# A change to a kernel

A Trainium2 kernel in Tile. Each change is traced through the code before it is run; then its result is given, and at the end why.

## The inputs

The reference program's inputs, by name, type and shape:

~~~text
x: float32 [4, 512, 512]
ctx_2048: float32 [4, 512, 512]
mask_Bx1xS2_ff0: float32 [4, 1, 512]
L0_attn_W_in: float32 [512, 1536]
L0_attn_b_in: float32 [1536]
L0_attn_W_out: float32 [512, 512]
L0_attn_b_out: float32 [512]
L0_attn_gamma: float32 [512]
L0_attn_beta: float32 [512]
L0_ffn_W_q: float32 [512, 128]
L0_ffn_keys: float32 [2, 64, 64]
L0_ffn_down_embed: float32 [1024, 512]
L0_ffn_up_embed: float32 [1024, 512]
L0_ffn_gate_w: float32 [512, 2048]
L0_ffn_up_w: float32 [512, 2048]
L0_ffn_down_w: float32 [2048, 512]
~~~

## The kernel

This version passes the check below. Lines that stand in the diff are not repeated here, as marked.

~~~python
from contextlib import ExitStack
import numpy as np
import concourse.bass as bass
import concourse.tile as tile
from concourse import mybir
from concourse.masks import make_identity
from concourse._compat import with_exitstack
F32 = mybir.dt.float32
FPR = mybir.dt.float32r
BF = mybir.dt.bfloat16
I32 = mybir.dt.int32
U32 = mybir.dt.uint32
AF = mybir.ActivationFunctionType
ALU = mybir.AluOpType
AX = mybir.AxisListType
TC = dict(schedule_with_timeline_sim=True)
B, S, D = 4, 512, 512
P = 128
NT = S // P
KC = D // P
FF = 2048
NPAIR = FF // 256
NKEY = 64
TOPK = 8
# ... lines 25 to 31 stand in the diff
def kernel_body(
    ctx: ExitStack,
    tc: tile.TileContext,
    x: bass.AP,
    ctx_in: bass.AP,
    mask: bass.AP,
    w_in: bass.AP,
    b_in: bass.AP,
    w_out: bass.AP,
    b_out: bass.AP,
    gamma: bass.AP,
    beta: bass.AP,
    w_q: bass.AP,
    keys: bass.AP,
    table: bass.AP,
    gate_w: bass.AP,
    up_w: bass.AP,
    down_w: bass.AP,
    trig: bass.AP,
    out: bass.AP,
):
    nc = tc.nc
    ve, sc, gp, pe = nc.vector, nc.scalar, nc.gpsimd, nc.tensor
    def pool(name, bufs, **kw):
        return ctx.enter_context(tc.tile_pool(name=name, bufs=bufs, **kw))
    const = pool("const", 1)
    xp = pool("xp", 1)
    wm = pool("wm", 12)
    ot = pool("ot", 11)
    raw = pool("raw", 2)
    xtp = pool("xtp", 4)
    xh = pool("xh", 4)
# ... lines 64 to 70 stand in the diff
    psA = pool("psA", 4, space=bass.MemoryType.PSUM)
    psB = pool("psB", 2, space=bass.MemoryType.PSUM)
    psC = pool("psC", 2, space=bass.MemoryType.PSUM)
    cnt = [0]
    def T(pl, shape, dt=F32, tag="t"):
        cnt[0] += 1
        import sys
        fr = sys._getframe(1)
        if fr.f_code.co_name in ("acc",):
            fr = fr.f_back
        loc = fr.f_locals
        lab = fr.f_code.co_name + "".join(f"_{k}{loc[k]}" for k in ("b", "p", "t", "f", "c", "kc", "pr") if isinstance(loc.get(k), int))
        return pl.tile(shape, dt, tag=tag, name=f"{lab}_{tag}{cnt[0]}")
    def acc(pl):
        return T(pl, [P, 512])
    X = [[T(xp, [P, D], F32, f"x{b}_{t}") for t in range(NT)] for b in range(B)]
    def load_x(b):
        for t in range(NT):
            nc.sync.dma_start(X[b][t], x[b, t * P : (t + 1) * P, :])
    w_in_r = w_in.rearrange("(k p) f -> p k f", p=P)
    w_out_r = w_out.rearrange("(h k p) f -> h p k f", h=2, p=P)
    def split(dst_hi, dst_lo, src, lo_eng):
        h = sc.copy(dst_hi, src)
        lo_eng.tensor_tensor(dst_lo, src, f32(dst_hi), ALU.subtract)
        return h
    load_x(0)
    in_raw = {}
    def load_in(c):
        r = T(ot, [P, KC, 256])
        nc.sync.dma_start(r, w_in_r[:, :, c * 256 : (c + 1) * 256])
        in_raw[c] = r
    load_in(2)
    gcol = T(const, [P, KC], F32, "gcol")
    bcol = T(const, [P, KC], F32, "bcol")
    qcol = T(const, [P, 12], F32, "qcol")
    with nc.allow_non_contiguous_dma(reason="small columns"):
        nc.scalar.dma_start(gcol, gamma.rearrange("(k p) -> p k", p=P))
        nc.scalar.dma_start(bcol, beta.rearrange("(k p) -> p k", p=P))
        nc.scalar.dma_start(qcol, b_in.rearrange("(k p) -> p k", p=P))
    load_in(3)
    load_in(4)
    load_in(5)
    load_x(1)
    trg = T(ot, [P, 2, S])
    nc.sync.dma_start(trg, trig.rearrange("p (c s) -> p c s", c=2))
    load_in(0)
# ... lines 117 to 122 stand in the diff
    ident = T(const, [P, P], F32, "ident")
    make_identity(nc, ident)
    identb = T(const, [P, P], BF, "identb")
    gp.tensor_copy(identb, ident)
    mhalf = T(const, [P, 8], F32, "mhalf")
    gp.memset(mhalf, -0.5)
    ones = T(const, [P, P], F32, "ones")
    gp.memset(ones, 1.0)
    iota8 = T(const, [P, TOPK], F32, "iota8")
    for m in range(TOPK):
        gp.memset(iota8[:, m : m + 1], float(m))
    amx = T(const, [P, B * NT], F32, "amx")
    amc = T(const, [P, 2 * B], F32, "amc")
    sc_col = T(const, [P, 8], F32, "sccol")
    WI = {}
    def split_in(c, eng):
        h, l = T(wm, [P, KC, 256], FPR), T(wm, [P, KC, 256], FPR)
        split(h, l, in_raw[c], eng)
        WI[c] = (h, l)
    def w_in_chunk(c):
        h, l = WI[c // 2]
        cs = slice((c % 2) * P, (c % 2 + 1) * P)
        return [(h[:, k, cs], l[:, k, cs]) for k in range(KC)]
    oh, ol = [None] * KC, [None] * KC
    gates = {}
    def gate(inst, key):
        if key in gates:
            tc.add_manual_dep(
                getattr(inst, "ins", inst),
                gates[key],
                mybir.DependencyInfo(mybir.DependencyClass.NoSync, mybir.DependencyReason.DATA),
                reason="slots",
            )
    def mark(inst, key):
        gates[key] = getattr(inst, "ins", inst).name
    def load_wout():
        for h2 in range(2):
            r = T(raw, [P, 2, 512])
            nc.sync.dma_start(r, w_out_r[h2])
            h, l = T(ot, [P, 2, 512], FPR), T(ot, [P, 2, 512], FPR)
            gate(split(h, l, r, gp), "kv1")
            for j in range(2):
                oh[2 * h2 + j] = h[:, j, :]
                ol[2 * h2 + j] = l[:, j, :]
    def mm3(ps, triples, start=True, stop=True):
        n = len(triples)
        last = None
        for i, (lh, ll, rh, rl) in enumerate(triples):
            pe.matmul(ps, lh, rh, start=start and i == 0, stop=False)
            pe.matmul(ps, lh, rl, start=False, stop=False)
            last = pe.matmul(ps, ll, rh, start=False, stop=stop and i == n - 1)
        return last
    def stats(mv, src):
        st = T(sm, [P, 6], F32, "st")
        ve.bn_stats(st, src)
        ve.bn_aggr(mv, st)
    def rstd(rs, var, n):
# ... lines 180 to 222 stand in the diff
        xn = ln_state[b][2]
        ps = acc(psC)
        for t in range(NT):
            pe.transpose(ps[:, t * P : (t + 1) * P], xn[t][:, kc * P : (kc + 1) * P], ident)
        v = T(vp, [P, S])
        sc.activation(v, ps, AF.Identity, bias=bcol[:, kc : kc + 1], scale=gcol[:, kc : kc + 1])
        sc.copy(XTh[b][:, kc, :], v)
        ve.tensor_tensor(XTl[b][:, kc, :], v, f32(XTh[b][:, kc, :]), ALU.subtract)
    KV = {}
    def kv_chunk(b, w, c):
        ps = acc(psA)
        ch = 4 * (w + 1) + c
        wc = w_in_chunk(ch)
        last = mm3(
            ps, [(wc[k][0], wc[k][1], XTh[b][:, k, :], XTl[b][:, k, :]) for k in range(KC)]
        )
        if c % 2 == 0:
            KV[b, w, c // 2] = T(ot, [P, 2, S])
        bias = qcol[:, ch : ch + 1]
        last = sc.activation(KV[b, w, c // 2][:, c % 2, :], ps, AF.Identity, bias=bias)
        q = T(yt, [P, S])
        sc.activation(q, ps, AF.Square, bias=bias)
        if c == 0:
            KV[b, w] = q
        else:
# ... lines 248 to 254 stand in the diff
                pe.matmul(
                    pss[:, w * NT + t : w * NT + t + 1],
                    KV[b, w][:, t * P : (t + 1) * P],
                    ones[:, 0:1],
                    start=True,
                    stop=True,
                )
        ss = T(sm, [P, 8], F32, "ss")
# ... lines 263 to 268 stand in the diff
        ve.tensor_tensor(
            dg,
            ident.unsqueeze(1).broadcast_to([P, NT, P]),
            r4.unsqueeze(2).broadcast_to([P, NT, P]),
            ALU.mult,
# ... lines 274 to 296 stand in the diff
        ve.tensor_scalar(am[:, 0:2], am[:, 0:2], 0.25, 0.5, ALU.mult, ALU.add)
        ve.tensor_scalar(am[:, 2:4], am[:, 2:4], 0.5, 0.5, ALU.mult, ALU.add)
        Acol[b] = am
    YT = {}
    def q_chunk(b, c):
        ps = acc(psB)
        wc = w_in_chunk(c)
        mm3(ps, [(wc[k][0], wc[k][1], XTh[b][:, k, :], XTl[b][:, k, :]) for k in range(KC)])
        y = T(yq, [P, S])
        ve.tensor_scalar(y, ps, qcol[:, c : c + 1], Acol[b][:, c : c + 1], ALU.add, ALU.mult)
        h, l = T(yt, [P, S], FPR), T(yt, [P, S], FPR)
        sc.copy(h, y)
        i = gp.tensor_tensor(l, y, f32(h), ALU.subtract)
        YT.setdefault(b, []).append((h, l))
        return i
    OP = {}
    def out_mm(b, t, ks):
        if t not in OP:
            OP[t] = acc(psA)
        cs = slice(t * P, (t + 1) * P)
        mm3(
            OP[t],
            [(YT[b][k][0][:, cs], YT[b][k][1][:, cs], oh[k], ol[k]) for k in ks],
# ... lines 320 to 338 stand in the diff
        ve.reciprocal(m1, m1)
# ... lines 340 to 352 stand in the diff
        i = sc.activation(y, src, AF.Copy, scale=sc_col[:, col : col + 1])
        m = T(xh, [P, 512])
        sc.activation(m, y, AF.Copy, scale=float(2.0**20))
        mi = m.bitcast(I32)
        ve.tensor_scalar(mi, mi, 0x7F800000, 0x00400000, ALU.bitwise_and, ALU.bitwise_or)
        ve.scalar_tensor_tensor(y, m, 1.5 * 2.0**14, y, ALU.max, ALU.add)
# ... lines 359 to 381 stand in the diff
            nc.sync.dma_start(mk, mask[b].broadcast_to([P, D]))
            CQ[b, "m"] = mk
# ... lines 384 to 425 stand in the diff
                [
                    (h[:, k, fs], l[:, k, fs], XTh[b][:, k, :], XTl[b][:, k, :])
                    for k in range(KC)
                ],
            )
            pss.append(ps)
        s = T(vp, [P, S])
        sc.activation(s, pss[0], AF.Silu)
        hh = T(yq, [P, S])
        ve.tensor_tensor(hh, s, pss[1], ALU.mult)
        h, l = T(yt, [P, S], FPR), T(yt, [P, S], FPR)
        sc.copy(h, hh)
        ve.tensor_tensor(l, hh, f32(h), ALU.subtract)
# ... lines 439 to 445 stand in the diff
            cs = slice(t * P, (t + 1) * P)
            mm3(
                ACCS[b][t],
                [(hl[0][:, cs], hl[1][:, cs], wh[:, j, :], wl[:, j, :])],
# ... lines 450 to 480 stand in the diff
            v8 = lambda tl, c: tl[:, c : c + 64].rearrange("p (a k) -> p a k", k=8)
            v16 = lambda tl: tl[:, 0:128].rearrange("p (a t k) -> p a t k", t=2, k=8)
            R[p] = dict(
                m8=v16(fb),
                i8=v16(ub),
                s8=v8(fb, 128),
                e=v8(fb, 192),
                uf=v8(fb, 256),
                xf=v8(fb, 320),
                sel=(v8(fb, 384), v8(fb, 448)),
                pk=v8(ub, 128),
                u=v8(ub, 192),
            )
        r = R[p]
        ps = acc(psC)
        for tt in range(4):
            T8 = half * 4 + tt
            for t in range(2):
                z = Z[p + 2 * t].rearrange("p j h -> p (j h)")
                pe.matmul(
                    ps[:, (tt * 2 + t) * 64 : (tt * 2 + t + 1) * 64],
                    z[:, T8 * P : (T8 + 1) * P],
                    keyT[:, t, :],
                    start=True,
                    stop=True,
                )
        s = T(vp, [P, 4, 2, 64])
        sc.copy(s, ps.rearrange("p (a t k) -> p a t k", a=4, t=2))
        for tt in range(4):
            T8 = half * 4 + tt
            for t in range(2):
                ve.max(r["m8"][:, T8, t, :], s[:, tt, t, :])
                ve.max_index(r["i8"][:, T8, t, :], r["m8"][:, T8, t, :], s[:, tt, t, :])
    def route_topk(p, half):
        r = R[p]
        al = T(xh, [P, 4, 8, 8])
        for tt in range(4):
            T8 = half * 4 + tt
            ve.tensor_tensor(
                al[:, tt],
                r["m8"][:, T8, 0, :].unsqueeze(2).broadcast_to([P, 8, 8]),
                r["m8"][:, T8, 1, :].unsqueeze(1).broadcast_to([P, 8, 8]),
                ALU.add,
            )
            flat = al[:, tt].rearrange("p a b -> p (a b)")
            ve.max(r["s8"][:, T8, :], flat)
            ve.max_index(r["pk"][:, T8, :], r["s8"][:, T8, :], flat)
    def route_finish(p):
        r = R[p]
        s8 = r["s8"]
        ix, sel = r["e"], r["sel"]
        for t, (op, a) in enumerate(((ALU.logical_shift_right, 3), (ALU.bitwise_and, 7))):
            u, uf, xf, so = r["u"], r["uf"], r["xf"], r["sel"][t]
            ve.tensor_scalar(u, r["pk"], a, None, op)
            ve.tensor_copy(uf, u)
            ve.tensor_copy(xf, r["i8"][:, :, t, :])
            oh8 = T(xh, [P, 8, 8, 8])
            ve.tensor_tensor(
                oh8.rearrange("p a k m -> p (a k) m"),
                uf.rearrange("p a k -> p (a k)").unsqueeze(2).broadcast_to([P, 64, 8]),
                iota8.unsqueeze(1).broadcast_to([P, 64, 8]),
                ALU.is_equal,
            )
            ve.tensor_tensor(oh8, oh8, xf.unsqueeze(2).broadcast_to([P, 8, 8, 8]), ALU.mult)
            ve.tensor_reduce(so, oh8, AX.X, ALU.add)
        ve.scalar_tensor_tensor(ix, sel[0], float(NKEY), sel[1], ALU.mult, ALU.add)
        idx = T(const, [P, 8, 8], U32, f"idx_{p}")
        ve.tensor_copy(idx, ix)
        near, far = r["uf"], r["xf"]
        ve.tensor_scalar(near, ix, float(NEXP - 1), None, ALU.is_lt)
        e = r["sel"][0]
        ve.tensor_tensor(e, s8, s8[:, :, 0:1].broadcast_to([P, 8, 8]), ALU.subtract)
        sc.activation(e, e, AF.Exp)
        sm8 = T(sm, [P, 8], F32, "sm8")
        ve.tensor_reduce(sm8, e, AX.X, ALU.add)
        ve.reciprocal(sm8, sm8)
        w = T(const, [P, 8, 9], F32, f"w_{p}")
        ve.tensor_tensor(e, e, sm8.unsqueeze(2).broadcast_to([P, 8, 8]), ALU.mult)
        ve.tensor_tensor(w[:, :, 0:8], e, near, ALU.mult)
        ve.tensor_tensor(far, e, w[:, :, 0:8], ALU.subtract)
        ve.tensor_reduce(w[:, :, 8:9], far, AX.X, ALU.add)
        R[p] = (w, idx)
    EX = {}
    G = []
    LAST = {}
    def load_last():
        g = T(ot, [P, 2 * D])
        nc.sync.dma_start(g, table[NEXP - 1 : NEXP, :].broadcast_to([P, 2 * D]))
        LAST["g"] = g
    def make_gather():
        for _ in range(6):
            g = T(ot, [P, 2 * D])
            gate(gp.memset(g, 0.0), "q3")
            G.append(g)
    def expert_gather(b, t, k):
        _, idx = R[b // 2]
        i = (b % 2) * 4 + t
        n = EX.get("n", 0)
        EX["n"] = n + 1
        g = G[n % 6]
        gp.indirect_dma_start(
            out=g,
            out_offset=None,
            in_=table,
            in_offset=bass.IndirectOffsetOnAxis(ap=idx[:, i, k : k + 1], axis=0),
            bounds_check=NEXP - 2,
# ... lines 587 to 740 stand in the diff
    "mask_Bx1xS2_ff0",
    "L0_attn_W_in",
    "L0_attn_b_in",
    "L0_attn_W_out",
    "L0_attn_b_out",
    "L0_attn_gamma",
    "L0_attn_beta",
    "L0_ffn_W_q",
    "L0_ffn_keys",
    "table",
    "L0_ffn_gate_w",
    "L0_ffn_up_w",
    "L0_ffn_down_w",
    "trig",
]
_OUTS = [((4, 512, 512), "float32")]
def _layout(inputs):
    a = {k: np.asarray(v) for k, v in inputs.items()}
    rot = D // 2
    perm = np.concatenate([np.arange(0, rot, 2), np.arange(1, rot, 2), np.arange(rot, D)])
    cols = np.concatenate([perm, D + perm, 2 * D + perm])
    a["L0_attn_W_in"] = a["L0_attn_W_in"][:, cols]
    a["L0_attn_b_in"] = a["L0_attn_b_in"][cols]
    a["L0_attn_W_out"] = a["L0_attn_W_out"][perm, :]
    a["table"] = np.concatenate([a.pop("L0_ffn_down_embed"), a.pop("L0_ffn_up_embed")], axis=1)
    inv = np.float32(1) / np.power(10000.0, np.arange(0, rot, 2) / rot).astype(np.float32)
    ang = (np.arange(S, dtype=np.float32)[:, None] * inv[None, :]).astype(np.float64)
    a["trig"] = np.concatenate([np.cos(2 * ang).T, np.sin(2 * ang).T], axis=1).astype(np.float32)
    return a
def kernel(**inputs):
    import concourse.bacc as _bacc
    import concourse.tile as _tile
    from concourse.bass_utils import run_bass_kernel_spmd as _run
    data = _layout(inputs)
    nc = _bacc.Bacc("TRN2", target_bir_lowering=False, num_devices=1)
    arrays, args = {}, []
    for name in _INS:
        a = np.ascontiguousarray(data[name])
        arrays[f"in_{name}_dram"] = a
        args.append(
            nc.dram_tensor(
                f"in_{name}_dram", a.shape, mybir.dt.from_np(a.dtype), kind="ExternalInput"
            ).ap()
        )
    for i, (shape, dtype) in enumerate(_OUTS):
        args.append(
            nc.dram_tensor(
                f"out_{i}_dram", shape, mybir.dt.from_np(np.dtype(dtype)), kind="ExternalOutput"
            ).ap()
        )
    with _tile.TileContext(nc, **TC) as tc:
        kernel_body(tc, *args)
    r = _run(nc, [arrays], core_ids=[0])
    return r.results[0]["out_0_dram"]
~~~

## The check

Each version is built for the chip and then run in the instruction-level simulator with its race detector on. The run must end, and the outputs must be finite and agree with the reference within bounds. A version can fail by a data race, a semaphore race, a deadlock, NaN or inf, wrong values, a read of memory that it has not written, or a refusal by the build. The simulator fills memory that was never written with NaN and refuses most reads of bytes that still belong to an earlier tile. Tile gives a tile its slot at its first write; tiles of one tag take their slots in the order in which the code first writes them, while other ready work may be reordered; a deadlock over slots is found when the kernel is built. The race detector takes semaphore waits and drains, with what follows from them, as order. Queue order serves between TensorE's matmuls and transposes, except in the row-tile case below; on another engine it does not order a compute instruction's write after an earlier compute instruction's read, whatever the distance. It also counts as data races, when nothing orders them, two engines on one PSUM bank and 32-partition quadrant, reads included; two matmuls from different row tiles of one tiling mode into one bank and quadrant; and two Pool instructions in which different Q7 cores both read or both write the same 16 partitions, the cores being counted from each operand's start partition. A wait on an engine's compute instruction covers its earlier compute instructions. Most reads of SBUF or PSUM bytes last written under another tensor's name are refused, padding included.

## Change 1, to the kernel above

~~~diff
--- before.py
+++ after.py
@@ -25,7 +25,7 @@
 NEXP = 1024
 LN_EPS = 1e-5
 FP8_MAX = 448.0
-HP = 150
+HP = 0
 def f32(ap):
     return ap.bitcast(F32)
 @with_exitstack
@@ -64,7 +64,7 @@
     vp = pool("vp", 2)
     yq = pool("yq", 2)
     qb = pool("qb", 2)
-    qt = pool("qt", 2)
+    qt = pool("qt", 1)
     yt = pool("yt", 8)
     bm = pool("bm", 1)
     sm = pool("sm", 3)
@@ -117,6 +117,8 @@
     load_in(1)
     bo = T(bm, [P, D])
     nc.sync.dma_start(bo, b_out.rearrange("(o f) -> o f", o=1).broadcast_to([P, D]))
+    wq = T(const, [P, KC, P], F32, "wq")
+    nc.sync.dma_start(wq, w_q.rearrange("(k p) f -> p k f", p=P))
     keyT = T(const, [P, 2, NKEY], F32, "keyT")
     for h in range(2):
         nc.sync.dma_start(keyT[h * 64 : (h + 1) * 64], keys.rearrange("t d k -> d t k"))
@@ -180,43 +182,38 @@
         v = T(sm, [P, n], F32, f"vpe{n}")
         ve.tensor_scalar(v, var, LN_EPS, None, ALU.add)
         gp.tensor_tensor(rs, v, mhalf[:, 0:n], ALU.pow)
-    def layernorm(dst, src):
+    LN = {}
+    def ln_a(key, src):
         mv = T(sm, [P, 2], F32, "mv")
         stats(mv, src)
         rs = T(sm, [P, 1], F32, "rs")
         rstd(rs, mv[:, 1:2], 1)
+        LN[key] = (mv, rs)
+    def ln_b(key, dst, src):
+        mv, rs = LN.pop(key)
         ve.tensor_scalar(dst, src, mv[:, 0:1], rs, ALU.subtract, ALU.mult)
-    def transpose_split(tiles, dst_hi, dst_lo, col):
-        for i, src in enumerate(tiles):
-            ps = acc(psC)
-            for kc in range(KC):
-                pe.transpose(ps[:, kc * P : (kc + 1) * P], src[:, kc * P : (kc + 1) * P], ident)
-            c0 = (col + i) * P
-            psv = ps.rearrange("p (k c) -> p k c", k=KC)
-            sc.copy(dst_hi[:, :, c0 : c0 + P], psv)
-            ve.tensor_tensor(
-                dst_lo[:, :, c0 : c0 + P], psv, f32(dst_hi[:, :, c0 : c0 + P]), ALU.subtract
-            )
     XTh, XTl = [None] * B, [None] * B
     ln_state = {}
-    def ln1_tile(b, t):
-        if t == 0:
+    def ln1_a(b, ts):
+        if b not in ln_state:
             ln_state[b] = (
                 T(sm, [P, NT, 2], F32, "mv4"),
                 T(sm, [P, NT], F32, "rs4"),
                 [T(xh, [P, D]) for _ in range(NT)],
             )
         mv, rs, xn = ln_state[b]
-        stats(mv[:, t, :], X[b][t])
-        if t % 2 == 1:
-            rstd(rs[:, t - 1 : t + 1], mv[:, t - 1 : t + 1, 1], 2)
-            for u in (t - 1, t):
-                ve.tensor_scalar(
-                    xn[u], X[b][u], mv[:, u, 0:1], rs[:, u : u + 1], ALU.subtract, ALU.mult
-                )
-    def ln1_bias(b):
-        for t in range(NT):
-            gp.tensor_tensor(X[b][t], X[b][t], bo, ALU.add)
+        for t in ts:
+            stats(mv[:, t, :], X[b][t])
+        t0, n = ts[0], len(ts)
+        rstd(rs[:, t0 : t0 + n], mv[:, t0 : t0 + n, 1], n)
+    def ln1_b(b, ts):
+        mv, rs, xn = ln_state[b]
+        for t in ts:
+            ve.tensor_scalar(
+                xn[t], X[b][t], mv[:, t, 0:1], rs[:, t : t + 1], ALU.subtract, ALU.mult
+            )
+    def ln1_bias(b, t):
+        gp.tensor_tensor(X[b][t], X[b][t], bo, ALU.add)
     def ln1_transpose(b, kc):
         if kc == 0:
             XTh[b], XTl[b] = T(xtp, [P, KC, S], FPR), T(xtp, [P, KC, S], FPR)
@@ -248,7 +245,8 @@
             gp.tensor_tensor(KV[b, w], KV[b, w], q, ALU.add)
         return last
     Acol = {}
-    def a_chain(b):
+    CH = {}
+    def chain_a(b):
         pss = acc(psC)
         for w in range(2):
             for t in range(NT):
@@ -263,6 +261,9 @@
         ve.tensor_copy(ss, pss[:, 0:8])
         rr = T(sm, [P, 8], F32, "rr")
         gp.tensor_tensor(rr, ss, mhalf, ALU.pow)
+        CH[b] = rr
+    def chain_b(b):
+        rr = CH[b]
         r4 = T(sm, [P, NT], F32, "r4")
         ve.tensor_tensor(r4, rr[:, 0:NT], rr[:, NT : 2 * NT], ALU.mult)
         dg = T(yq, [P, NT, P])
@@ -274,23 +275,31 @@
         )
         psr = acc(psC)
         pe.matmul(psr, ones, dg.rearrange("p t c -> p (t c)"), start=True, stop=True)
-        rb = psr.unsqueeze(1).broadcast_to([P, 2, S])
+        CH[b] = psr
+    def chain_c(b):
+        rb = CH[b].unsqueeze(1).broadcast_to([P, 2, S])
         K0, K2, V0, V2 = KV[b, 0, 0], KV[b, 0, 1], KV[b, 1, 0], KV[b, 1, 1]
-        am = T(sm, [P, 8], F32, "am")
         ve.tensor_tensor(K0, K0, rb, ALU.mult)
         xc = T(ot, [P, 2, S])
         gp.tensor_tensor(xc[:, 0, :], K0[:, 0, :], V0[:, 1, :], ALU.mult)
         gp.tensor_tensor(xc[:, 1, :], K0[:, 1, :], V0[:, 0, :], ALU.mult)
         gp.tensor_tensor(xc[:, 0, :], xc[:, 0, :], xc[:, 1, :], ALU.add)
         ve.tensor_tensor(K2, K2, rb, ALU.mult)
-        def ttr(o, i0, i1, a):
-            ve.tensor_tensor_reduce(o, i0, i1, 1.0, 0.0, ALU.mult, ALU.add, am[:, a : a + 1])
+        CH[b] = (xc, T(sm, [P, 8], F32, "am"))
+    def ttr(b, o, i0, i1, a):
+        am = CH[b][1]
+        ve.tensor_tensor_reduce(o, i0, i1, 1.0, 0.0, ALU.mult, ALU.add, am[:, a : a + 1])
+    def chain_d(b):
+        K0, K2, V2 = KV[b, 0, 0], KV[b, 0, 1], KV[b, 1, 1]
         for j in range(2):
-            ttr(V2[:, j, :], K2[:, j, :], V2[:, j, :], 2 + j)
-        ttr(V0, K0, V0, 4)
+            ttr(b, V2[:, j, :], K2[:, j, :], V2[:, j, :], 2 + j)
+    def chain_e(b):
+        xc, am = CH[b]
+        K0, V0 = KV[b, 0, 0], KV[b, 1, 0]
+        ttr(b, V0, K0, V0, 4)
         ve.tensor_tensor(V0[:, 0, :], V0[:, 0, :], V0[:, 1, :], ALU.subtract)
-        ttr(V0[:, 0, :], V0[:, 0, :], trg[:, 0, :], 5)
-        ttr(xc[:, 0, :], xc[:, 0, :], trg[:, 1, :], 6)
+        ttr(b, V0[:, 0, :], V0[:, 0, :], trg[:, 0, :], 5)
+        ttr(b, xc[:, 0, :], xc[:, 0, :], trg[:, 1, :], 6)
         ve.tensor_tensor(am[:, 5:6], am[:, 5:6], am[:, 6:7], ALU.subtract)
         ve.tensor_tensor(am[:, 0:1], am[:, 4:5], am[:, 5:6], ALU.add)
         ve.tensor_tensor(am[:, 1:2], am[:, 4:5], am[:, 5:6], ALU.subtract)
@@ -320,19 +329,26 @@
             start=ks[0] == 0,
             stop=ks[-1] == KC - 1,
         )
-    def out_fin(b, t):
+    def out_a(b, t):
         ps = OP.pop(t)
         xt = X[b][t]
         ve.scalar_tensor_tensor(xt, xt, 2.0, ps, ALU.mult, ALU.add)
-        layernorm(xt, xt)
+        ln_a((b, t), xt)
+    def out_b(b, t):
+        xt = X[b][t]
+        ln_b((b, t), xt, xt)
         ve.tensor_reduce(
             amx[:, b * NT + t : b * NT + t + 1], xt, AX.X, ALU.max, apply_absolute_value=True
         )
-    def global_max(col_dst, src, bias):
+    GM = {}
+    def gmax_a(src):
         m = T(sm, [P, 1], F32, "gm")
         ve.tensor_reduce(m, src, AX.X, ALU.max)
         ps = acc(psC)
         pe.transpose(ps[0:1, 0:P], m, ident)
+        GM["p"] = ps
+    def gmax_b():
+        ps = GM["p"]
         m1 = T(sm, [1, 1], F32, "gm1")
         ve.tensor_reduce(m1, ps[0:1, 0:P], AX.X, ALU.max)
         ve.tensor_scalar(m1, m1, 1e-12, None, ALU.max)
@@ -340,13 +356,11 @@
         ve.tensor_scalar(m1, m1, FP8_MAX, None, ALU.mult)
         ps2 = acc(psC)
         pe.matmul(ps2[:, 0:1], ones[0:1, :], m1, start=True, stop=True)
-        ve.tensor_copy(sc_col[:, col_dst : col_dst + 1], ps2[:, 0:1])
+        GM["q"] = ps2
+    def gmax_c(c):
+        ve.tensor_copy(sc_col[:, c : c + 1], GM["q"][:, 0:1])
         ve.tensor_scalar(
-            sc_col[:, col_dst + 1 : col_dst + 2],
-            sc_col[:, col_dst : col_dst + 1],
-            float(2.0**20),
-            None,
-            ALU.mult,
+            sc_col[:, c + 1 : c + 2], sc_col[:, c : c + 1], float(2.0**20), None, ALU.mult
         )
     def quantize(dst, src, col):
         y = T(yq, [P, 512])
@@ -359,23 +373,22 @@
         ve.scalar_tensor_tensor(dst, m, 1.5 * 2.0**14, y, ALU.max, ALU.subtract, reverse1=True)
         return i
     ctx_r = ctx_in.rearrange("b (k p) f -> b p k f", p=P)
-    def ctx_amax(b):
-        for h in range(2):
-            r = T(raw, [P, 2, 512])
-            nc.sync.dma_start(r, ctx_r[b, :, 2 * h : 2 * h + 2, :])
-            ve.tensor_reduce(
-                amc[:, 2 * b + h : 2 * b + h + 1], r, AX.XY, ALU.max, apply_absolute_value=True
-            )
+    def ctx_amax(b, h):
+        r = T(raw, [P, 2, 512])
+        nc.sync.dma_start(r, ctx_r[b, :, 2 * h : 2 * h + 2, :])
+        ve.tensor_reduce(
+            amc[:, 2 * b + h : 2 * b + h + 1], r, AX.XY, ALU.max, apply_absolute_value=True
+        )
     CQ = {}
-    def ctx_quant(b):
-        cq = T(ot, [P, KC, 512], BF)
-        for h in range(2):
-            r = T(raw, [P, 2, 512])
-            nc.sync.dma_start(r, ctx_r[b, :, 2 * h : 2 * h + 2, :])
-            for j in range(2):
-                gate(quantize(cq[:, 2 * h + j, :], r[:, j, :], 2), "kv3")
-        CQ[b] = cq
-    def cross_tile(b, t, first):
+    def ctx_quant(b, k):
+        if k == 0:
+            CQ[b] = T(ot, [P, KC, 512], BF)
+        if k % 2 == 0:
+            CQ["r"] = T(raw, [P, 2, 512])
+            nc.sync.dma_start(CQ["r"], ctx_r[b, :, k : k + 2, :])
+        gate(quantize(CQ[b][:, k, :], CQ["r"][:, k % 2, :], 2), "kv3")
+    CT = {}
+    def c_quant(b, t):
         xt = X[b][t]
         if t == 0:
             mk = T(bm, [P, D])
@@ -384,42 +397,70 @@
         q = T(qb, [P, D], BF)
         quantize(q, xt, 0)
         gp.tensor_tensor(xt, xt, CQ[b, "m"], ALU.add)
+        CT[b, t] = q
+    def c_mm(b, t, pool=None):
+        xt = X[b][t]
+        q = CT.pop((b, t))
         pst = T(psC, [P, KC, P], BF)
         for k in range(KC):
             pe.transpose(pst[:, k, :], q[:, k * P : (k + 1) * P], identb)
         qT = T(qt, [P, KC, P], BF)
         sc.copy(qT, pst)
-        ps = acc(psB if first else psC)
+        ps = acc(pool or psC)
         for k in range(KC):
             pe.matmul(ps, qT[:, k, :], CQ[b][:, k, :], start=k == 0, stop=k == KC - 1)
         ve.scalar_tensor_tensor(xt, ps, sc_col[:, 4:5], xt, ALU.mult, ALU.add)
-        layernorm(xt, xt)
-    def x2t_tile(b, t):
+        ln_a((b, t), xt)
+    def c_norm(b, t):
+        ln_b((b, t), X[b][t], X[b][t])
+    def x2_transpose(b, t, build, q, pool=None):
+        src = X[b][t]
+        ps = acc(pool or psC)
+        for kc in range(KC):
+            pe.transpose(ps[:, kc * P : (kc + 1) * P], src[:, kc * P : (kc + 1) * P], ident)
+        psv = ps.rearrange("p (k c) -> p k c", k=KC)
+        if build:
+            if t == 0:
+                XTh[b], XTl[b] = T(xtp, [P, KC, S], FPR), T(xtp, [P, KC, S], FPR)
+            cs = slice(t * P, (t + 1) * P)
+            hi = XTh[b][:, :, cs]
+            sc.copy(hi, psv)
+            ve.tensor_tensor(XTl[b][:, :, cs], psv, f32(hi), ALU.subtract)
+        if q:
+            xf = T(vp, [P, KC, P])
+            sc.copy(xf, psv)
+            query(b, t, xf)
+    Z = {}
+    def query(b, t, xf):
+        ps = acc(psC)
+        for k in range(KC):
+            pe.matmul(ps[:, 0:P], wq[:, k, :], xf[:, k, :], start=k == 0, stop=k == KC - 1)
         if t == 0:
-            XTh[b], XTl[b] = T(xtp, [P, KC, S], FPR), T(xtp, [P, KC, S], FPR)
-        transpose_split([X[b][t]], XTh[b], XTl[b], t)
+            Z[b] = T(ot, [P, S, 2])
+            gp.memset(Z[b], 0.0)
+        for h in range(2):
+            hs = slice(h * 64, (h + 1) * 64)
+            sc.copy(Z[b][hs, t * P : (t + 1) * P, h], ps[hs, 0:P])
     gate_r = gate_w.rearrange("(k p) f -> p k f", p=P)
     up_r = up_w.rearrange("(k p) f -> p k f", p=P)
     down_r = down_w.rearrange("(f p) d -> p f d", p=P)
     WP = {}
-    def load_pair(key, pr):
-        tiles = []
+    def load_w(key, pr, w):
         fs = slice(pr * 256, (pr + 1) * 256)
-        for src in (gate_r[:, :, fs], up_r[:, :, fs], down_r[:, 2 * pr : 2 * pr + 2, :]):
-            shp = [P] + [int(s) for s in src.shape[1:]]
-            r = T(raw, shp)
-            nc.sync.dma_start(r, src)
-            h, l = T(wm, shp, FPR), T(wm, shp, FPR)
-            gate(split(h, l, r, gp), "kv3")
-            tiles.append((h, l))
-        WP[key, pr] = tiles
+        src = (gate_r[:, :, fs], up_r[:, :, fs], down_r[:, 2 * pr : 2 * pr + 2, :])[w]
+        shp = [P] + [int(v) for v in src.shape[1:]]
+        r = T(raw, shp)
+        nc.sync.dma_start(r, src)
+        h, l = T(wm, shp, FPR), T(wm, shp, FPR)
+        gate(split(h, l, r, gp), "kv3")
+        WP[key, pr, w] = (h, l)
     ACCS = {}
     def mlp_gu(b, f):
         pr, j = f // 2, f % 2
         fs = slice(j * P, (j + 1) * P)
         pss = []
         for w in range(2):
-            h, l = WP[b, pr][w]
+            h, l = WP[b, pr, w]
             ps = acc(psB)
             mm3(
                 ps,
@@ -439,7 +480,7 @@
         return h, l
     def mlp_down(b, f, hl):
         pr, j = f // 2, f % 2
-        wh, wl = WP[b, pr][2]
+        wh, wl = WP[b, pr, 2]
         if f == 0:
             ACCS[b] = [acc(psA) for _ in range(NT)]
         for t in range(NT):
@@ -450,31 +491,15 @@
                 start=f == 0,
                 stop=f == 2 * NPAIR - 1,
             )
-    def final_tile(b, t):
-        xt = X[b][t]
-        ve.tensor_tensor(xt, xt, ACCS[b][t], ALU.add)
+    def final_add(b, t):
+        ve.tensor_tensor(X[b][t], X[b][t], ACCS[b][t], ALU.add)
+    def final_a(b, t):
+        ln_a((b, t), X[b][t])
+    def final_b(b, t):
         o = T(xh, [P, D])
-        layernorm(o, xt)
+        ln_b((b, t), o, X[b][t])
         nc.sync.dma_start(out[b, t * P : (t + 1) * P, :], o)
-    WQ = {}
-    Z = {}
     R = {}
-    def load_wq():
-        r = T(raw, [P, KC, P])
-        nc.sync.dma_start(r, w_q.rearrange("(k p) f -> p k f", p=P))
-        h, l = T(yt, [P, KC, P], FPR), T(yt, [P, KC, P], FPR)
-        split(h, l, r, gp)
-        WQ["w"] = (h, l)
-    def query(b):
-        h, l = WQ["w"]
-        ps = acc(psC)
-        mm3(ps, [(h[:, k, :], l[:, k, :], XTh[b][:, k, :], XTl[b][:, k, :]) for k in range(KC)])
-        z = T(ot, [P, S, 2])
-        gp.memset(z, 0.0)
-        for h in range(2):
-            hs = slice(h * 64, (h + 1) * 64)
-            sc.copy(z[hs, :, h], ps[hs, :])
-        Z[b] = z
     def route_scores(p, half):
         if half == 0:
             fb, ub = T(xh, [P, 512]), T(xh, [P, 512], U32)
@@ -587,154 +612,212 @@
             oob_is_err=False,
         )
         EX[b, t, k] = g
-    def expert_group(b, t, gi):
+    def expert_dots(b, t, gi):
         w = R[b // 2][0]
         i = (b % 2) * 4 + t
         EX[b, t, 8] = LAST["g"]
         dots = T(sm, [P, 3], F32, "dots")
-        xt = X[b][t]
-        ks = range(3 * gi, 3 * gi + 3)
-        for j, k in enumerate(ks):
+        for j in range(3):
+            k = 3 * gi + j
             g = EX[b, t, k]
-            junk = EX["junk"] if k == 8 else g[:, 0:D]
+            junk = T(vp, [P, D]) if k == 8 else g[:, 0:D]
             ve.tensor_tensor_reduce(
-                junk, xt, g[:, 0:D], 1.0, 0.0, ALU.mult, ALU.add, dots[:, j : j + 1]
+                junk, X[b][t], g[:, 0:D], 1.0, 0.0, ALU.mult, ALU.add, dots[:, j : j + 1]
             )
         ew = T(sm, [P, 3], F32, "ew")
         sc.activation(ew, dots, AF.Silu)
-        ve.tensor_tensor(ew, ew, w[:, i, 3 * gi : 3 * gi + 3], ALU.mult)
+        gp.tensor_tensor(ew, ew, w[:, i, 3 * gi : 3 * gi + 3], ALU.mult)
+        EX[b, t, "w"] = ew
+    def expert_axpy(b, t, gi):
+        ew = EX[b, t, "w"]
+        xt = X[b][t]
         if gi == 0:
             EX["acc"] = T(xh, [P, D])
         a = EX["acc"]
-        for j, k in enumerate(ks):
-            src = xt if k == 0 else a
-            dst = xt if k == 8 else a
+        for j in range(3):
+            k = 3 * gi + j
             ve.scalar_tensor_tensor(
-                dst, EX[b, t, k][:, D:], ew[:, j : j + 1], src, ALU.mult, ALU.add
-            )
-    def expert_junk(b, t):
-        EX["junk"] = T(vp, [P, D])
+                xt if k == 8 else a,
+                EX[b, t, k][:, D:],
+                ew[:, j : j + 1],
+                xt if k == 0 else a,
+                ALU.mult,
+                ALU.add,
+            )
     split_in(2, ve)
-    for t in range(NT):
-        ln1_tile(0, t)
+    ln1_a(0, [0, 1])
+    ln1_a(0, [2, 3])
+    ln1_b(0, [0, 1, 2, 3])
     for kc in range(KC):
         ln1_transpose(0, kc)
     split_in(3, ve)
     split_in(4, gp)
     split_in(5, gp)
     gp.tensor_scalar(bo, bo, 0.5, None, ALU.mult)
+    def do(side, i):
+        for fn, *args in side.get(i, []):
+            fn(*args)
     def kv(b, side):
         for i in range(8):
             last = kv_chunk(b, i // 4, i % 4)
-            if i < len(side):
-                side[i]()
+            do(side, i)
         mark(last, f"kv{b}")
-        a_chain(b)
-    def qout(b, side):
-        ln1_bias(b)
+    def qout(b, side, oside):
         for c in range(NT):
             i = q_chunk(b, c)
+            do(side, c)
         mark(i, f"q{b}")
         for t in range(NT):
             out_mm(b, t, range(0, KC - 1))
-            if t < len(side):
-                side[t]()
+            do(oside, t)
         for t in range(NT):
             out_mm(b, t, range(KC - 1, KC))
-            out_fin(b, t)
-    ln = lambda b: [lambda t=t: ln1_tile(b, t) for t in range(NT)]
-    xt_ = lambda b: [lambda k=k: ln1_transpose(b, k) for k in range(KC)]
-    kv(0, ln(1) + xt_(1))
+            out_a(b, t)
+            if t > 0:
+                out_b(b, t - 1)
+            do(oside, NT + t)
+        out_b(b, NT - 1)
+    def merge(*ds):
+        r = {}
+        for d in ds:
+            for k, v in d.items():
+                r.setdefault(k, []).extend(v)
+        return r
+    def ln_side(b, i0):
+        return {
+            i0: [(ln1_a, b, [0, 1])],
+            i0 + 1: [(ln1_a, b, [2, 3])],
+            i0 + 2: [(ln1_b, b, [0, 1])],
+            i0 + 3: [(ln1_b, b, [2, 3])],
+        }
+    def xt_side(b, i0):
+        return {i0 + k: [(ln1_transpose, b, k)] for k in range(KC)}
+    def bias_side(b, i0):
+        return {i0 + t: [(ln1_bias, b, t)] for t in range(NT)}
+    chain = lambda b: {
+        0: [(chain_a, b)],
+        1: [(chain_b, b)],
+        2: [(chain_c, b)],
+        3: [(chain_d, b)],
+        4: [(chain_e, b)],
+    }
+    chain_q = lambda b: {k: v for k, v in chain(b).items() if k < 4}
+    chain_o = lambda b: {0: [(chain_e, b)]}
+    cq = lambda b, i0: {i0 + k: [(ctx_quant, b, k)] for k in range(KC)}
+    kv(0, merge(ln_side(1, 0), xt_side(1, 4)))
     split_in(0, ve)
     split_in(1, ve)
     load_x(2)
     load_x(3)
-    kv(1, ln(2))
+    kv(1, merge(chain(0), ln_side(2, 4), bias_side(0, 4)))
     load_wout()
-    for b in range(B):
-        ctx_amax(b)
     load_last()
-    global_max(2, amc, 0)
-    qout(0, xt_(2))
-    kv(2, ln(3))
-    qout(1, xt_(3))
-    kv(3, [])
-    qout(2, [])
-    ctx_quant(0)
-    qout(3, [])
+    qout(0, chain_q(1), merge(chain_o(1), xt_side(2, 0)))
+    kv(2, merge(ln_side(3, 0), bias_side(1, 4), {i: [(ctx_amax, i // 2, i % 2)] for i in range(8)}))
+    qout(1, chain_q(2), merge(chain_o(2), xt_side(3, 0)))
+    kv(3, merge(bias_side(2, 0), bias_side(3, 4), {2: [(gmax_a, amc)], 3: [(gmax_b,)], 4: [(gmax_c, 2)]}))
+    qout(2, chain_q(3), merge(chain_o(3), cq(0, 0)))
+    qout(3, {0: [(load_w, 0, 0, 0)], 1: [(load_w, 0, 0, 1)], 2: [(load_w, 0, 0, 2)]}, {})
     make_gather()
-    ctx_quant(2)
-    load_pair(0, 0)
-    global_max(0, amx, 0)
+    gmax_a(amx)
+    gmax_b()
+    gmax_c(0)
     cc = sc_col[:, 4:5]
     ve.tensor_tensor(cc, sc_col[:, 0:1], sc_col[:, 2:3], ALU.mult)
     ve.reciprocal(cc, cc)
-    for t in range(NT):
-        cross_tile(0, t, True)
-        x2t_tile(0, t)
+    for i in range(NT + 2):
+        if i < NT:
+            c_quant(0, i)
+        if 0 < i <= NT:
+            c_mm(0, i - 1, psA)
+        if i > 1:
+            c_norm(0, i - 2)
+            x2_transpose(0, i - 2, True, False, psB)
     def experts(b):
+        grp = [(t, gi) for t in range(NT) for gi in range(3)]
+        def gat(i):
+            if i < len(grp):
+                t, gi = grp[i]
+                for k in range(3 * gi, min(8, 3 * gi + 3)):
+                    expert_gather(b, t, k)
+        todo = [(0.0, lambda: (gat(0), gat(1)))]
+        for i, (t, gi) in enumerate(grp):
+            todo.append((2.2, lambda t=t, gi=gi: expert_dots(b, t, gi)))
+            todo.append((1.9, lambda i=i, t=t, gi=gi: (expert_axpy(b, t, gi), gat(i + 2))))
+        return todo
+    def cross(b, build):
         todo = []
-        def gat(t, gi):
-            for k in range(3 * gi, min(8, 3 * gi + 3)):
-                expert_gather(b, t, k)
-        grp = [(t, gi) for t in range(NT) for gi in range(3)]
-        for i, (t, gi) in enumerate(grp):
-            def step(i=i, t=t, gi=gi):
-                if i == 0:
-                    gat(*grp[0])
-                if i + 1 < len(grp):
-                    gat(*grp[i + 1])
-                if gi == 2:
-                    expert_junk(b, t)
-                expert_group(b, t, gi)
-            todo.append(step)
+        for i in range(NT + 3):
+            if i < NT:
+                todo.append((1.55, lambda i=i: (ctx_quant(b, i))))
+            if 0 < i <= NT:
+                todo.append((1.55, lambda i=i: c_quant(b, i - 1)))
+            if 1 < i <= NT + 1:
+                todo.append((1.4, lambda i=i: c_mm(b, i - 2)))
+            if i > 2:
+                todo.append(
+                    (1.0, lambda i=i: (c_norm(b, i - 3), x2_transpose(b, i - 3, build, True)))
+                )
         return todo
-    def cross(b):
-        return [lambda t=t: cross_tile(b, t, False) for t in range(NT)]
-    def x2t(b):
-        return [lambda t=t: x2t_tile(b, t) for t in range(NT)]
     def routing(p):
         return [
-            lambda: query(p),
-            lambda: query(p + 2),
-            lambda: route_scores(p, 0),
-            lambda: route_scores(p, 1),
-            lambda: route_topk(p, 0),
-            lambda: route_topk(p, 1),
-            lambda: route_finish(p),
+            (1.5, lambda: route_scores(p, 0)),
+            (1.5, lambda: route_scores(p, 1)),
+            (1.5, lambda: route_topk(p, 0)),
+            (1.5, lambda: route_topk(p, 1)),
+            (5.0, lambda: route_finish(p)),
         ]
-    inter = lambda a, b: [y for x in zip(a, b) for y in x]
+    xt2 = lambda b: [(0.65, lambda t=t: x2_transpose(b, t, True, False)) for t in range(NT)]
+    q0 = [(0.0, lambda t=t: x2_transpose(0, t, False, True)) for t in range(NT)]
+    order = [0, 2, 1, 3]
     background = {
-        0: [load_wq] + inter(cross(2), x2t(2)) + routing(0)
-        + [lambda: ctx_quant(1)] + inter(cross(1), x2t(1)) + experts(0),
-        1: [lambda: ctx_quant(3)] + inter(cross(3), x2t(3)) + [load_wq] + routing(1) + experts(1),
-        3: x2t(2) + experts(3),
-        2: experts(2),
+        0: q0 + cross(2, True) + routing(0) + experts(0) + cross(1, False),
+        2: xt2(1) + cross(3, False) + routing(1) + experts(2),
+        1: xt2(3) + experts(1),
+        3: experts(3),
     }
-    order = [0, 1, 3, 2]
-    steps = [(b, pr) for b in order for pr in range(NPAIR)]
-    for b in order:
+    steps = [(b, pr, w) for b in order for pr in range(NPAIR) for w in range(3)]
+    loaded = 3
+    for bi, b in enumerate(order):
         todo = background[b]
-        n = len(todo)
-        done = 0
+        if bi > 0:
+            pb = order[bi - 1]
+            fin = []
+            for t in range(NT):
+                final_add(pb, t)
+                fin.append((0.8, lambda t=t: final_a(pb, t)))
+                if t > 0:
+                    fin.append((0.4, lambda t=t: final_b(pb, t - 1)))
+            fin.append((0.4, lambda: final_b(pb, NT - 1)))
+            todo = fin + todo
+        total = sum(c for c, _ in todo)
+        spent = 0.0
+        pos = 0
         prev = None
-        for f in range(2 * NPAIR):
-            if f % 2 == 0:
-                i = steps.index((b, f // 2)) + 1
-                if i < len(steps):
-                    load_pair(*steps[i])
+        nf = 2 * NPAIR
+        for f in range(nf):
+            n = loaded + (1 if f % 2 == 0 else 2)
+            while loaded < min(n, len(steps)):
+                load_w(*steps[loaded])
+                loaded += 1
             with tc.high_priority(offset=HP):
                 hl = mlp_gu(b, f)
             if prev is not None:
                 mlp_down(b, f - 1, prev)
             prev = hl
-            want = n * (f + 1) // (2 * NPAIR - 1)
-            while done < min(n, want):
-                todo[done]()
-                done += 1
-        mlp_down(b, 2 * NPAIR - 1, prev)
-        for t in range(NT):
-            final_tile(b, t)
+            want = total * (f + 1) / (nf - 1)
+            while pos < len(todo) and spent + todo[pos][0] * 0.5 <= want:
+                spent += todo[pos][0]
+                todo[pos][1]()
+                pos += 1
+        assert pos == len(todo)
+        mlp_down(b, nf - 1, prev)
+    for t in range(NT):
+        final_add(order[-1], t)
+        final_a(order[-1], t)
+        if t > 0:
+            final_b(order[-1], t - 1)
+    final_b(order[-1], NT - 1)
 _INS = [
     "x",
     "ctx_2048",
~~~

### Trace

**Step 1, hunks in order.**
- `HP = 0`; `qt` goes from 2 buffers to 1.
- `wq` is a new const tile, [P, 4, 128] F32, filled by DMA.
- `layernorm` splits into `ln_a`/`ln_b` (tags mv, rs); `ln1_tile` splits into `ln1_a`/`ln1_b`; `ln1_bias` becomes per tile.
- `a_chain` splits into `chain_a`..`chain_e`, with state in `CH`; `out_fin` and `global_max` are split.
- `ctx_amax`, `ctx_quant` and `cross_tile` become per-piece calls (raw, ot, qb, qt, psC or psA).
- `x2_transpose`/`query` use F32 `wq` and `xf` in vp; `Z` is filled per tile.
- `load_pair` becomes `load_w`; finals are split; `expert_group` splits into dots and axpy.
- The driver uses side dictionaries, costed lists and order `[0, 2, 1, 3]`.

**Step 2, SBUF space.** `wq` adds 2048 bytes per partition and `qt` gives back 1024. Every omitted region reappears in the diff, so the sum can be formed.
- xp 32768, wm 49152, ot 45056, raw 8192, xtp 32768, xh 8192, vp 4096, yq 4096, qb 2048, qt 1024, yt 16384, bm 2048: 205824.
- const with 32-byte rounding: gcol, bcol, qcol 128; ident 512; identb 256; mhalf 32; ones 512; iota8 32; amx 64; amc 32; sccol 32; wq 2048; keyT 512; idx 512; w 576: 5248.
- sm: 16 tags of 32 bytes, 3 buffers: 1536.

The total is 212608. The Trainium skill's SBUF page gives about 208 KiB usable, which is 212992. It fits with a few hundred bytes to spare. PSUM stays at 4+2+2 banks.

**Step 3, ot slots (11) up to the MLP.** The question is whether delaying the chain keeps too many KV tiles alive.
- `kv(1)`: trg, KV0 ×4, KV1 ×4, xc0 make 10; raws 0 and 1 were freed by `split_in(0)` and `split_in(1)`. `chain_e(0)` at i=4 frees KV0 and xc0.
- `load_wout` and `load_last`: trg, KV1 ×4, four weight tiles, LAST make 10. `chain_c(1)` adds xc1: 11, exactly full.
- `chain_e(1)` at oside 0 frees five, so KV2 brings 10 and xc2 11. KV3 and xc3 repeat this.
- In `qout(2)`, `merge(chain_o(3), cq(0, 0))` puts `chain_e(3)` before `ctx_quant(0, 0)`, so CQ[0] finds room.

Every first write needs only releases that come earlier in the code.

**Step 4, ot in the MLP.** LAST and six G make 7. Z0, CQ2 and Z2 bring 10. Later Z1, CQ3 and Z3 also bring 10, since Z0 and Z2 end with `routing(0)`. This fits.

**Step 5, wm (12) and raw (2).** At f=0 pair 0 holds 6 and one weight adds 2; at f=1 two more make 12. At f=2, gate and up of pair 0 are finished, its down tiles remain: 8+2. `mlp_down(b, 1, prev)` at f=2 frees those, and f=3 reaches 6+6. At f=14 and 15 the next batch's pair 0 is loaded, and `mlp_down(b, nf - 1, prev)` precedes the next f=0. `steps` has 96 entries, three ahead throughout, so each `WP[b, pr, w]` exists before use. In raw, `CQ["r"]` may stay over several `load_w` calls, but each of those tiles is read by its own `split` at once, so two buffers suffice.

**Step 6, smaller pools.**
- xh: `xn` of batch 2 lives from `kv(1)` to `qout(0)`, and that of batch 3 from `kv(2)` to `qout(1)`; no quantize falls between. Routing holds fb and ub plus one temporary.
- yt: KV[1,0] and KV[1,1] are read by `chain_a(1)` right after `q_chunk(1's predecessor, batch 0, c=0)`, before the eight YT tiles are complete.
- qb: q(i-1) and q(i-2) make 2. qt is written and consumed inside one `c_mm`.
- mv and rs: a(t) with b(t-1) pending makes 2 of 3.
- psC: `psr` or `GM["q"]` crosses one side step with at most one other bank. psA: all four `final_add(pb, t)` run before the next ACCS.
- xtp: XT2 follows XT0, then `xt2(1)` takes XT0's pair after batch 0's MLP and `xt2(3)` takes XT2's.

No cycle over slots appears.

**Step 7, order of values in X.** Does an expert update reach X before it is transposed? q0 precedes `experts(0)`; `cross(2, True)` is in background 0; `xt2(1)` precedes `experts(1)`; `xt2(3)` precedes `experts(3)`. `R[b // 2]`: R[0] needs Z0 and Z2 (background 0), R[1] needs Z1 and Z3, ready in background 2 before `experts(2)`. The bias comes after `ln1_b` and before `out_a` for all four batches: in `kv(1)`, `kv(2)`, and twice in `kv(3)`. `bo` has then ended, so `mk` may take the single bm slot.

**Step 8, experts.** G reuse: groups 0 and 1 fill G0-G5; `gat(2)` after axpy 0 takes G0, G1; `gat(3)` after axpy 1 takes G2-G4; `gat(4)` after axpy 2 takes G5, G0, G1, all consumed. Middle: `gat(6)` takes G4, G5, G0 after groups 3 and 4. Skipped rows keep finite data because of the memset, with weight zero. The last groups gather nothing. `gp.tensor_tensor(ew, ...)` has only SBUF operands at partition 0.

**Step 9, closures and the pacing assertion.** `pb` is bound late in `fin`, yet all entries run before the next `bi`. At f=15 `want` is total × 16/15, above total − c/2, so `pos == len(todo)`.

**Step 10, new operands.** `wq` and `xf` are both F32 with K=128; the result has 128 columns, in one bank. `wq` is filled once by DMA. `Z[b]` is zeroed whole by Pool, then ScalarE writes `Z[b][hs, t * P : (t + 1) * P, h]`, four tiles with two heads each. The layout equals the removed `z[hs, :, h]`. `amc` has all eight columns after `kv(2)`, before `gmax_a`. Columns 2 and 3 of `sc_col` precede `ctx_quant`, and column 4 precedes `c_mm`.

**Step 11, PSUM readers.** In `x2_transpose` with build and q, VectorE reads `psv` in the subtraction and `sc.copy(xf, psv)` reads the same bank with no data link between them. The Trainium skill's PSUM page says that read against read collides. Tile serializes any same-bank pair of two engines within a tensor, and both read the one tile `ps`. The pair is ordered.

**Step 12, correction and weighing.** The label in step 6 means `q_chunk(0, 0)`, which takes two YT tiles before `chain_a(1)`; the count stands. No fault was found on the printed lines. Riskiest are the pair of reads in step 11, closed by Tile's bank tracking of `ps`, and the margin of a few hundred bytes. The forecast is a pass, with a small remainder for a PSUM race or a space refusal.

Verdict before the run: it passes the check (chance of passing: 80 in 100).

### Result

The version read memory that it had not written, or went out of bounds.

~~~text
RuntimeError: Attempt to read data for sbuf tensor ctx_quant_b2_t512_2264 (id: 403) accessed memory that's potentially conflicting with
  - load_wout_t159_699 (line 83, id: 138)
~~~

## Trying a fix

The message says that a read of `ctx_quant_b2_t512` met bytes still belonging to `load_wout_t159`. The raw slots have been refilled many times since `load_wout`, so the tile is `CQ[2]`, which took an `ot` slot of an output-weight tile. `cross(2, True)` queues, at i=2, `ctx_quant(2, 2)`, `c_quant(2, 1)` and `c_mm(2, 0)`. That `c_mm` multiplies by `CQ[b][:, k, :]` for all four k, but slice 3 is first written by `ctx_quant(2, 3)` at i=3. The line `todo.append((1.4, lambda i=i: c_mm(b, i - 2)))` set it off; step 4 counted slots only. `cross(1, False)` and `cross(3, False)` share the slip; batch 0 is quantized whole in `qout(2)`. A repair must put the first `c_mm` behind slice 3. Delaying `c_mm` alone would make the third q tile, in code order written before the first `c_mm`, wait for one of the two `qb` slots, so `c_quant` and `c_norm` shift too.

~~~diff
--- before.py
+++ after.py
@@ -748,14 +748,14 @@
     def cross(b, build):
         todo = []
-        for i in range(NT + 3):
+        for i in range(NT + 4):
             if i < NT:
                 todo.append((1.55, lambda i=i: (ctx_quant(b, i))))
-            if 0 < i <= NT:
-                todo.append((1.55, lambda i=i: c_quant(b, i - 1)))
             if 1 < i <= NT + 1:
-                todo.append((1.4, lambda i=i: c_mm(b, i - 2)))
-            if i > 2:
+                todo.append((1.55, lambda i=i: c_quant(b, i - 2)))
+            if 2 < i <= NT + 2:
+                todo.append((1.4, lambda i=i: c_mm(b, i - 3)))
+            if i > 3:
                 todo.append(
-                    (1.0, lambda i=i: (c_norm(b, i - 3), x2_transpose(b, i - 3, build, True)))
+                    (1.0, lambda i=i: (c_norm(b, i - 4), x2_transpose(b, i - 4, build, True)))
                 )
         return todo
~~~

At i=3 the order becomes `ctx_quant(b, 3)`, `c_quant(b, 1)`, `c_mm(b, 0)`, so every slice of `CQ[b]` is written before its first read, for batches 1, 2 and 3. At most two q tiles and two mv/rs pairs are pending, as before, and `ot` still peaks at 10. The list keeps its 16 entries and its cost total, so the pacing assertion holds. The remaining risk is a later fault that the early stop hid. Chance of passing: 80 in 100.

The patched version passed the check.

The run confirms the new order and that nothing behind the early stop fails; the patched version was not run on a chip. The patch cures the fault: in code order the first `c_mm` of a batch now follows its last `ctx_quant`. "so `c_quant` and `c_norm` shift too" is false for `c_norm`: at i - 3 it already follows `c_mm`. "`ot` still peaks at 10" holds for the MLP only; step 3 reaches 11.

## Why change 1 failed

The rule comes from the check: most reads of bytes last written under another tensor's name are refused, and this one was. Before the change, `ctx_quant(b)` filled the whole tile in one call before any `cross_tile` of that batch.

A chip would be harmed too, by the code: the read is traced before the write, so tile 0 of batches 2, 1 and 3 would multiply old bytes (not run).

The trace in hindsight. Step 7 missed it. It asked about order for X, `R` and `bo`, never for `CQ[b]`. Step 10 came close with "Columns 2 and 3 of `sc_col` precede `ctx_quant`, and column 4 precedes `c_mm`", but never asked whether all of `CQ[b]` precedes `c_mm`. Writing out the `cross` loop for i = 0 to 3 would have shown it. The split of `ctx_quant` was noted in step 1 but not followed to its reader.

Step 3 also overcounts: in `kv(1)` two KV1 tiles exist when `chain_c(0)` first writes xc0 at i = 2, so trg, KV0 ×4, KV1 ×2 and xc0 make 8, not 10. K2 and V2 have their last use in `chain_d`, one side step before `chain_e`, so `chain_e(1)` frees three tiles itself, not five. These slips do no harm. Step 12's "No fault was found on the printed lines" rested on trips of `cross` that were not written out.

To carry over. When a call that filled a whole tile is split into pieces and interleaved with its reader, list the calls trip by trip and check that each piece is written before the first read of its bytes; a call that reads all pieces must follow the last of them.
